# A change to a kernel

A Trainium2 kernel in raw Bass. Each change is traced through the code before it is run; then its result is given, and at the end why.

## The inputs

From the reference program:

~~~python
kernel_name = 'mk_perceiver_d1_seqx_r4_7af2ab'
~~~

The reference program's inputs, by name, type and shape:

~~~text
x: float32 [2, 256, 512]
ctx_1024: float32 [2, 4096, 256]
mask_BxS2_bf1: bool [2, 4096]
L0_xattn_Wq: float32 [512, 2048]
L0_xattn_Wk: float32 [256, 1024]
L0_xattn_Wv: float32 [256, 1024]
L0_xattn_Wo: float32 [2048, 512]
L0_attn_q_w: float32 [512, 512]
L0_attn_q_b: float32 [512]
L0_attn_k_w: float32 [512, 512]
L0_attn_k_b: float32 [512]
L0_attn_v_w: float32 [512, 512]
L0_attn_v_b: float32 [512]
L0_attn_o_w: float32 [512, 512]
L0_attn_o_b: float32 [512]
L0_ffn_gate_w: float32 [512, 8]
L0_ffn_w1: float32 [8, 512, 2048]
L0_ffn_b1: float32 [8, 2048]
L0_ffn_w2: float32 [8, 2048, 512]
L0_ffn_b2: float32 [8, 512]
L0_ffn_wd: float32 [8, 512, 32]
L0_ffn_wu: float32 [8, 32, 512]
L0_ffn_sw1: float32 [512, 2048]
L0_ffn_sb1: float32 [2048]
L0_ffn_sw2: float32 [2048, 512]
L0_ffn_sb2: float32 [512]
L0_ffn_swd: float32 [512, 32]
L0_ffn_swu: float32 [32, 512]
~~~

## The kernel

This version passes the check below. Parts that the changes do not touch are left out, as marked.

~~~python
import concourse.bass as bass
from concourse import mybir
from contextlib import ExitStack
F32 = mybir.dt.float32
F32R = mybir.dt.float32r
BF16 = mybir.dt.bfloat16
U8 = mybir.dt.uint8
U32 = mybir.dt.uint32
ACT = mybir.ActivationFunctionType
ALU = mybir.AluOpType
AX = mybir.AxisListType
P = 128
BANK = 512
B, TQ, D = 2, 256, 512
TT = B * TQ // P
RT = TQ // P
KC = D // P
S, DC = 4096, 256
CC = DC // P
SCH = S // P
SB = S // BANK
H, HKV, HD = 16, 8, 128
GRP = H // HKV
EPS = 1e-5
NEG = -3.0e38
class Tensors:
    def __init__(self, nc, ctx, tag):
        self.nc, self.ctx, self.tag = nc, ctx, tag
    def sb(self, name, shape, dt=F32):
        return self.ctx.enter_context(self.nc.sbuf_tensor(f"{self.tag}_{name}", shape, dt))
    def ps(self, name, shape=(P, BANK), dt=F32):
        return self.ctx.enter_context(self.nc.psum_tensor(f"{self.tag}_{name}", list(shape), dt))
    def sem(self, name):
        return self.ctx.enter_context(self.nc.semaphore(f"{self.tag}_{name}"))
# ... lines 35 to 45 left out
def ln_vector(v, ch, X, out, w, root_ready, var_ready):
    for i in range(TT):
        v.bn_stats(w["stats"][:, i, :], X[:, i, :]).then_inc(ch.sem, 1)
# ... lines 49 to 71 left out
    at = i * KC // RT * D + c % (KC // RT) * D
# ... lines 73 to 78 left out
def queries(nc, x, wq, ctx_in, q_dram, X, ident, prob):
# ... lines 80 to 82 left out
    with ExitStack() as ctx:
# ... lines 84 to 92 left out
        xT_ps, xT_hi, xT_lo, w_hi, w_lo, q_ps, q_done, chain, ctx_ld = (
            t.sem(n) for n in ("xT_ps", "xT_hi", "xT_lo", "w_hi", "w_lo", "q_ps", "q_done", "chain", "ctx_ld"))
# ... lines 95 to 98 left out
        def _(sp):
            for n in range(B):
                sp.dma_start(X[:, n * RT:(n + 1) * RT, :], x[n, :, :].rearrange("(r p) d -> p r d", p=P)).then_inc(x_ld, 16)
            with sp.Fori(0, H // SLOTS) as r:
                for i in range(SLOTS):
                    sp.wait_ge(w_lo, r * SLOTS + (i + 1))
# ... lines 105 to 110 left out
        def _(pool):
# ... lines 112 to 116 left out
        def _(v):
            ch = Chain(v, chain)
            v.sem_inc(w_lo, SLOTS)
            v.wait_ge(x_ld, B * 16)
            ln_vector(v, ch, X, xn, ln, root_ready, var_ready)
# ... lines 122 to 125 left out
            with v.Fori(0, H // SLOTS) as r:
                for i in range(SLOTS):
                    v.wait_ge(w_hi, r * SLOTS + (i + 1))
                    v.tensor_tensor(wl[i % WB][:, :, :], wq_sb[:, i, :, :], wh[i % WB][:, :, :].bitcast(F32), ALU.subtract).then_inc(w_lo, 1)
        @block.scalar
        def _(act):
# ... lines 132 to 141 left out
            def weight_high(r, i):
                act.wait_ge(wq_ld[i], r * 16 + 16)
                act.wait_ge(q_ps, r * SLOTS + (i + 1))
                act.activation(wh[i % WB][:, :, :], wq_sb[:, i, :, :], ACT.Copy).then_inc(w_hi, 1)
# ... lines 146 to 165 left out
        def _(pe):
# ... lines 167 to 174 left out
            with pe.Fori(0, H // SLOTS) as r:
                for i in range(SLOTS):
                    pe.wait_ge(w_lo, r * SLOTS + (SLOTS + i + 1))
                    pe.wait_ge(q_done, r * SLOTS + (i + 1))
                    for n, (w, y, c) in enumerate((w, y, c) for w, y in ((wl, xh), (wh, xl), (wh, xh)) for c in range(KC)):
                        m = pe.matmul(ps[i % QB][:, :], w[i % WB][:, c, :], y[:, c, :], start=n == 0, stop=n == 3 * KC - 1)
                    m.then_inc(q_ps, 1)
def cross(nc, ctx_in, mask, wk, wv, wo, q_dram, v_dram, attn_w, X, ident, prob):
    RING = 4
    QT = GRP * RT
    NC = BANK // P
    KR = 4
# ... lines 187 to 194 stand in the diff
    def ctx_at(n, c):
        return c if n == 0 else (n * 2 + c if n < 2 else 4 + (n - 2) * (CC + NC) + 2 + c)
    def v_at(n, q):
        if n < SB - 2:
            return 4 + n * (CC + NC) + q + (CC if q >= 2 else 0)
# ... lines 200 to 208 stand in the diff
        at = b * PER_BATCH + FIRST + (QT if b else 0)
        if isinstance(g, int) and g == 0:
            return at
        at += SB + QT * SB + (QT if b else 0)
        if isinstance(g, int) and g == 1:
            return at
        at += SB + QT * SB
        return (g - 2) * (SB + QT * SB + QT) + at
    PER_BATCH = FIRST + HKV * (SB + QT * SB) + (HKV - 2) * QT
    LAST = PER_BATCH * B + 4 * QT
    with ExitStack() as ctx:
        t_ = Tensors(nc, ctx, "crs")
        ctxh, ctxl = t_.sb("ctxh", [P, CC, S], F32R), t_.sb("ctxl", [P, CC, S], F32R)
        kh, kl = t_.sb("kh", [P, KR, BANK], F32R), t_.sb("kl", [P, KR, BANK], F32R)
        vraw = t_.sb("vraw", [P, NC, HD])
        vh, vl = t_.sb("vh", [P, VR, NC, HD], F32R), t_.sb("vl", [P, VR, NC, HD], F32R)
        pth, ptl = t_.sb("pth", [P, PT, BANK], F32R), t_.sb("ptl", [P, PT, BANK], F32R)
        more = t_.sb("more", [P, RT, S])
        maskb = t_.sb("maskb", [P, S], BF16)
        qf = t_.sb("qf", [P, GRP, TQ])
        qh, ql = t_.sb("qh", [P, GRP, TQ], F32R), t_.sb("ql", [P, GRP, TQ], F32R)
        wf = t_.sb("wf", [P, CC, HD])
        wh, wl = t_.sb("wh", [P, CC, HD], F32R), t_.sb("wl", [P, CC, HD], F32R)
        wo_sb = t_.sb("wo", [P, GRP, D])
# ... lines 233 to 239 stand in the diff
        def probs(t, start, stop):
            return (prob, more)[t // RT][:, t % RT, start:stop]
        def wv_raw(quad):
            return more[:, :, (0, 3)[quad] * BANK:((0, 3)[quad] + 1) * BANK]
        def v_pair(n):
            return more[:, n // 2 % 2, BANK:3 * BANK].rearrange("p (j r n) -> p j r n", j=4, r=2)
        def v_out(n):
            return v_pair(n)[:, :, n % 2, :]
        mask_u8 = [more[:, r, 4 * BANK:5 * BANK].bitcast(U8) for r in range(2)]
        def wv_part(ring, quad, c):
            return ring[:, quad * CC + c, :]
        ring = [t_.ps(f"ring{i}") for i in range(RING)]
        tp = [t_.ps(f"tp{i}") for i in range(PT)]
        ov = t_.ps("ov")
        names = ("mask_ld", "q_ld", "wk_ld", "wo_ld", "wv_ld", "ring_full", "ring_free", "keys_hi", "q_hi", "q_lo", "w_hi", "w_lo", "v_ld", "v_hi", "v_lo", "max_ready", "p_ready", "pt_full", "pt_hi", "pt_lo",
                 "pv_done", "o_hi", "o_lo", "mask_ok", "inv_chain", "any_chain", "scores_seen")
        s = {n: t_.sem(n) for n in names}
        ctx_ld = [t_.sem(f"ctx_ld{i}") for i in range(2)]
        v_st = [t_.sem(f"v_st{i}") for i in range(VST)]
        block = ctx.enter_context(nc.Block())
        def first_base(b):
# ... lines 261 to 266 stand in the diff
            return b * ((CC + HKV) * SB) + n * CC + c + 1
        def k_count(b, u, n):
            return (b + 1) * (CC * SB) + u * SB + (n + 1)
        def wv_count(b, quad):
            return b * (QUADS + HKV) + quad + 1
        def q_count(b, u):
# ... lines 273 to 278 left out
        def _(sp):
            def keys_weight(j):
                sp.dma_start(wf[:, :, :], wk[:, bass.ds(j * HD, HD)].rearrange("(c p) n -> p c n", p=P)).then_inc(s["wk_ld"], 16)
            def query_load(b, j):
                sp.dma_start(qf[:, :, :], q_dram[bass.ds(j * GRP, GRP), :, b * TQ:(b + 1) * TQ].rearrange("h p n -> p h n")).then_inc(s["q_ld"], 16)
            def output_weight(j):
                sp.dma_start(wo_sb[:, :, :], wo[bass.ds(j * (GRP * HD), GRP * HD), :].rearrange("(h p) d -> p h d", p=P)).then_inc(s["wo_ld"], 16)
            def values_weight(quad):
                sp.dma_start(wv_raw(quad), wv[:, quad * BANK:(quad + 1) * BANK].rearrange("(c p) n -> p c n", p=P)).then_inc(s["wv_ld"], 16)
            def values_load(b, j, n, u):
                if not (isinstance(u, int) and u == 0 and n == 0):
                    sp.wait_ge(s["v_lo"], u * SB + n)
                sp.dma_start(vraw[:, :, :], v_dram[b, bass.ds(j, 1), :, n * NC:(n + 1) * NC, :].rearrange("o p k n -> p (o k) n")).then_inc(s["v_ld"], 16)
            def values_store(b, n, quad, at):
                i = quad * SCH + n
                if n % 2:
                    sp.wait_ge(s["ring_free"], first_base(b) + first_op(b) + at + 1)
# ... lines 296 to 300 left out
            for b in range(B):
                u0 = b * HKV
                if b == 0:
                    values_weight(0)
                    values_weight(1)
                    for r in range(2):
                        sp.dma_start(mask_u8[r], mask[b:b + 1, r * (S // 2):(r + 1) * (S // 2)].to_broadcast([P, S // 2])).then_inc(s["mask_ld"], 16)
# ... lines 308 to 310 left out
                else:
                    sp.wait_ge(s["w_lo"], wo_count(u0 - 2))
                    output_weight(HKV - 1)
                for n in range(SB + V_LAG):
                    if b and n < SB:
                        if n < SB - 1:
                            values_load(b - 1, HKV - 1, n + 1, u0 - 1)
                        sp.wait_ge(s["pt_full"], (u0 - 1) * SCH + (n + 1) * NC)
                        if n == 0:
                            values_weight(0)
                        if n == 3:
                            sp.wait_ge(s["wv_ld"], (b * QUADS + 1) * 16)
# ... lines 323 to 327 left out
                        if n == 4:
                            for r in range(2):
                                sp.dma_start(mask_u8[r], mask[b:b + 1, r * (S // 2):(r + 1) * (S // 2)].to_broadcast([P, S // 2])).then_inc(s["mask_ld"], 16)
# ... lines 331 to 333 left out
                if b:
                    keys_weight(0)
                    sp.wait_ge(s["q_lo"], q_count(b - 1, u0 - 1))
                    query_load(b, 0)
                for n in range(SCH):
                    values_store(b, n, 1, CC * SB + SCH + n)
                values_stored(b)
                values_load(b, 0, 0, u0)
                sp.wait_ge(s["w_lo"], wk_count(u0))
                keys_weight(1)
                sp.wait_ge(s["q_lo"], q_count(b, u0))
                query_load(b, 1)
                if b:
                    sp.wait_ge(s["w_lo"], wo_count(u0 - 1))
                    output_weight(0)
                def group(g, u, first, last):
                    sp.wait_ge(s["w_lo"], wk_count(u + 1))
                    if not last:
                        keys_weight(g + 1)
                    if not first:
                        sp.wait_ge(s["w_lo"], wo_count(u - 1))
                        output_weight(g - 1)
                    for n in range(SB - 1):
                        values_load(b, g - 1, n + 1, u)
                        if n == 2 and not last:
                            sp.wait_ge(s["q_lo"], q_count(b, u + 1))
# ... lines 360 to 365 left out
            sp.wait_ge(s["w_lo"], wo_count(G - 2))
            output_weight(HKV - 1)
            for n in range(SB - 1):
                values_load(B - 1, HKV - 1, n + 1, G - 1)
                if n % 2:
                    i = n // 2
                    sp.wait_ge(s["pt_full"], (G - 1) * SCH + (i + 1) * (2 * NC))
                    raw_weight_load(sp, prob, i, attn_w[i], s["mask_ld"])
            sp.wait_ge(s["mask_ld"], (B * 2 + len(attn_w) * RT) * 16)
        @block.gpsimd
        def _(pool):
            def values_low(u, n):
                pool.wait_ge(s["v_hi"], u * SB + (n + 1))
                nc.gpsimd.tensor_tensor(vl[:, n % VR, :, :], vraw[:, :, :], vh[:, n % VR, :, :].bitcast(F32), ALU.subtract).then_inc(s["v_lo"], 1)
            def output_low(u):
                pool.wait_ge(s["w_hi"], wo_count(u))
                nc.gpsimd.tensor_tensor(wol[:, :, :], wo_sb[:, :, :], woh[:, :, :].bitcast(F32), ALU.subtract).then_inc(s["w_lo"], 1)
            def keys_low(u):
                pool.wait_ge(s["w_hi"], wk_count(u))
                nc.gpsimd.tensor_tensor(wl[:, :, :], wf[:, :, :], wh[:, :, :].bitcast(F32), ALU.subtract).then_inc(s["w_lo"], 1)
            def mask_bias(b):
                pool.wait_ge(s["mask_ld"], (b + 1) * 32)
                for n in range(MASKS):
                    k = S // MASKS
                    nc.gpsimd.tensor_scalar(maskb[:, n * k:(n + 1) * k], mask_u8[n // 2][:, n % 2 * k:(n % 2 + 1) * k],
                                            1.0, -NEG, ALU.subtract, ALU.mult).then_inc(s["mask_ok"], 1)
            def group(u, last=False):
                for n in range(SB):
                    if n < SB - 1:
                        values_low(u, n + 1)
                    elif not last:
# ... lines 397 to 399 left out
                    if n == SB - 2 and not last:
                        keys_low(u + 2)
            for b in range(B):
                if b == 0:
                    mask_bias(0)
                    keys_low(0)
                else:
# ... lines 407 to 411 left out
                    pool.wait_ge(s["ring_free"], PER_BATCH)
                    mask_bias(b)
                    keys_low(b * HKV)
                values_low(b * HKV, 0)
                keys_low(b * HKV + 1)
# ... lines 417 to 426 left out
                if n == 3:
                    output_low(u)
        @block.scalar
        def _(act):
            def exp_piece(u, n, t):
# ... lines 432 to 439 stand in the diff
                    act.wait_ge(s["pv_done"], u * SCH + (k - PT + 1))
                act.activation(pth[:, k % PT, :], tp[k % PT][:, :], ACT.Copy).then_inc(s["pt_hi"], 1)
            def values_high(u, n):
                act.wait_ge(s["v_ld"], u * (SB * 16) + (n + 1) * 16)
                if not (isinstance(u, int) and u == 0 and n < VR):
                    act.wait_ge(s["pv_done"], u * SCH + (n - VR + 1) * NC)
                act.activation(vh[:, n % VR, :, :], vraw[:, :, :], ACT.Copy).then_inc(s["v_hi"], 1)
            def keys_high(R, n, op):
                act.wait_ge(s["ring_full"], R + (k_at(n, op) + 1))
                act.activation(kh[:, n % KR, :], ring[k_at(n, op) % RING][:, :], ACT.Copy).then_inc(s["keys_hi"], 1)
            def keys_weight_high(u):
                act.wait_ge(s["wk_ld"], u * 16 + 16)
                act.activation(wh[:, :, :], wf[:, :, :], ACT.Copy).then_inc(s["w_hi"], 1)
            def query_high(u, R):
                act.wait_ge(s["q_ld"], u * 16 + 16)
                act.wait_ge(s["ring_full"], R)
                act.activation(qh[:, :, :], qf[:, :, :], ACT.Copy).then_inc(s["q_hi"], 1)
            def output_weight_high(u, done):
                act.wait_ge(s["wo_ld"], u * 16 + 16)
                act.wait_ge(s["ring_full"], done)
                act.activation(woh[:, :, :], wo_sb[:, :, :], ACT.Copy).then_inc(s["w_hi"], 1)
            def output_high(u):
                act.wait_ge(s["pv_done"], u * SCH + SCH)
                act.activation(oh, ov[:, :], ACT.Copy).then_inc(s["o_hi"], 1)
            def context_high(b, n, c):
                at = first_op(b) + ctx_at(n, c)
                act.wait_ge(s["ring_full"], first_base(b) + at + 1)
                act.activation(ctxh[:, c, n * BANK:(n + 1) * BANK], ring[at % RING][:, :], ACT.Copy).then_inc(s["keys_hi"], 1)
            def values_weight_high(b, quad):
                act.wait_ge(s["wv_ld"], (b * QUADS + (quad + 1 if b else QUADS)) * 16)
                if b:
                    act.wait_ge(s["ring_full"], first_base(b))
                act.activation(kh[:, quad * CC:(quad + 1) * CC, :], wv_raw(quad), ACT.Copy).then_inc(s["q_hi"], 1)
            def first_part(b):
                u = b * HKV - 1
                for n in range(SB + V_LAG):
                    if b and n == 0:
                        output_high(u - 1)
                        for t in range(QT):
                            exp_piece(u, 0, t)
                    if n == (2 if b else 0):
                        values_weight_high(b, 0)
                    if b and n == 2:
                        output_weight_high(u, first_base(b) + QT)
                    if n == (6 if b else 3):
                        values_weight_high(b, 1)
# ... lines 486 to 519 stand in the diff
                                else:
                                    values_high(u + 1, 0)
                    if 1 <= n <= SB - 3:
                        keys_high(R, n + 2, op)
                    if n == SB - 2 and not last:
                        keys_weight_high(u + 2)
                if not pv:
                    values_high(u + 1, 0)
            for b in range(B):
# ... lines 529 to 535 left out
                group(u0 + HKV - 2, ring_base(b, HKV - 1), True, True, True)
            u = G - 1
            output_high(u - 1)
            for t in range(QT):
                exp_piece(u, 0, t)
            for n in range(SB):
# ... lines 542 to 555 stand in the diff
            def keys_low(b, R, u, n, op):
                v.wait_ge(s["keys_hi"], k_count(b, u, n))
                v.tensor_tensor(kl[:, n % KR, :], ring[k_at(n, op) % RING][:, :], kh[:, n % KR, :].bitcast(F32), ALU.subtract).then_inc(s["ring_free"], 1)
            def scores_out(R, n, t, op):
                at = s_at(n, t, op)
                v.wait_ge(s["ring_full"], R + (at + 1))
                v.sem_inc(s["scores_seen"], 1)
                v.tensor_tensor_reduce(probs(t, n * BANK, (n + 1) * BANK), ring[at % RING][:, :], maskb[:, n * BANK:(n + 1) * BANK],
                                       op0=ALU.add, op1=ALU.max, scale=1.0, scalar=NEG, accum_out=mx[:, t, n:n + 1]).then_inc(s["ring_free"], 1)
            def maxima(R, op):
# ... lines 566 to 572 stand in the diff
                v.wait_ge(s["inv_chain"], u * 3 + 2)
                v.tensor_scalar(rinv[:, :], rinv[:, :], anyv[:, 0:1], None, ALU.mult).then_inc(s["inv_chain"], 1)
            def residual(b, R, at, t, u):
                if t == 0:
                    v.wait_ge(s["inv_chain"], u * 3 + 3)
                if t >= RT:
                    v.wait_ge(s["ring_free"], R + (at - RT + 1))
                v.wait_ge(s["ring_full"], R + (at + 1))
                w = X[:, b * RT + t % RT, :]
                v.scalar_tensor_tensor(w, ring[at % RING][:, :], rinv[:, t:t + 1], w, ALU.mult, ALU.add).then_inc(s["ring_free"], 1)
# ... lines 583 to 585 left out
            def query_low(b, u):
                v.wait_ge(s["q_hi"], q_count(b, u))
                v.tensor_tensor(ql[:, :, :], qf[:, :, :], qh[:, :, :].bitcast(F32), ALU.subtract).then_inc(s["q_lo"], 1)
            def context_low(b, n, c):
                at = first_op(b) + ctx_at(n, c)
                v.wait_ge(s["keys_hi"], ctx_count(b, n, c))
                v.tensor_tensor(ctxl[:, c, n * BANK:(n + 1) * BANK], ring[at % RING][:, :],
                                ctxh[:, c, n * BANK:(n + 1) * BANK].bitcast(F32), ALU.subtract).then_inc(s["ring_free"], 1)
            def values_weight_low(b, quad):
                v.wait_ge(s["q_hi"], wv_count(b, quad))
                v.tensor_tensor(kl[:, quad * CC:(quad + 1) * CC, :], wv_raw(quad), kh[:, quad * CC:(quad + 1) * CC, :].bitcast(F32),
                                ALU.subtract).then_inc(s["q_lo"], 1)
            def values_out(b, i, place):
                at = first_op(b) + place
                if b or i >= 2 * VST:
# ... lines 601 to 610 stand in the diff
                v.tensor_scalar(anyv[:, :], anyv[:, :], 0.0, None, ALU.is_ge).then_inc(s["any_chain"], 1)
                v.wait_ge(s["any_chain"], b * (SB + 2) + SB + 2)
            def first_part(b):
                u = b * HKV - 1
                R = first_base(b)
# ... lines 616 to 623 stand in the diff
                        values_weight_low(b, 1)
# ... lines 625 to 630 stand in the diff
                            for c in range(CC):
                                context_low(b, n - CTX_LAG, c)
                if b:
                    output_low(u)
# ... lines 635 to 657 stand in the diff
                            if n == 0 and t == 0:
                                for i in range(VST):
                                    v.wait_ge(v_st[i], v_stored(b))
                            scores_out(R, n, t, op)
                    if pv and 1 <= n <= SB - 3:
                        keys_low(b, R, u + 1, n + 2, op)
                    if not pv and n <= SB - 4:
                        keys_low(b, R, u + 1, n + 3, op)
                if pv:
# ... lines 667 to 670 left out
            for b in range(B):
                u0 = b * HKV
                first_part(b)
                group(b, u0 - 1, ring_base(b, 0), b > 0, False)
                group(b, u0, ring_base(b, 1), False, True)
                with v.Fori(2, HKV) as g:
# ... lines 677 to 686 stand in the diff
                residual(B - 1, LAST - QT, t, t, u)
        @block.tensor
        def _(pe):
            def free(R, at):
                pe.wait_ge(s["ring_free"], R + (at - RING + 1))
            def project(R, at, t, u):
                if t == 0:
                    pe.wait_ge(s["o_lo"], u + 1)
                    pe.wait_ge(s["w_lo"], wo_count(u))
                free(R, at)
                for n, (o, w) in enumerate(((ol, woh), (oh, wol), (oh, woh))):
                    m = pe.matmul(ring[at % RING][:, :], o[:, t * P:(t + 1) * P], w[:, t // RT, :], start=n == 0, stop=n == 2)
                m.then_inc(s["ring_full"], 1)
            def context_turn(b, n, c):
# ... lines 701 to 703 left out
                if first_base(b) + at >= RING:
                    free(first_base(b), at)
                for q in range(NC):
                    col = n * BANK + q % 2 * DC + c * P
                    m = pe.transpose(ring[at % RING][:, q * P:(q + 1) * P], prob[:, q // 2, col:col + P], ident[:, :])
                m.then_inc(s["ring_full"], 1)
            def values_make(b, k, quad, place):
                at = first_op(b) + place
                if k == 0:
                    pe.wait_ge(s["q_lo"], wv_count(b, quad))
                if quad == 0 and k % NC == 0:
                    pe.wait_ge(s["ring_free"], first_base(b) + first_op(b) + ctx_at(k // NC, CC - 1) + 1)
                free(first_base(b), at)
                for i, (x, w, c) in enumerate((x, w, c) for x, w in ((ctxl, kh), (ctxh, kl), (ctxh, kh)) for c in range(CC)):
                    m = pe.matmul(ring[at % RING][:, :], x[:, c, k * P:(k + 1) * P], wv_part(w, quad, c), start=i == 0, stop=i == 3 * CC - 1)
                m.then_inc(s["ring_full"], 1)
            def keys_make(R, n, op):
                at = k_at(n, op)
                free(R, at)
                cols = slice(n * BANK, (n + 1) * BANK)
                for i, (w, x, c) in enumerate((w, x, c) for w, x in ((wl, ctxh), (wh, ctxl), (wh, ctxh)) for c in range(CC)):
                    m = pe.matmul(ring[at % RING][:, :], w[:, c, :], x[:, c, cols], start=i == 0, stop=i == 3 * CC - 1)
                m.then_inc(s["ring_full"], 1)
            def score(R, n, t, op):
                at = s_at(n, t, op)
                if t == 0:
                    pe.wait_ge(s["ring_free"], R + (k_at(n, op) + 1))
                free(R, at)
                rows = slice(t % RT * P, (t % RT + 1) * P)
                for i, (a, w) in enumerate(((ql, kh), (qh, kl), (qh, kh))):
# ... lines 734 to 741 stand in the diff
                    m = pe.transpose(tp[k % PT][:, t * P:(t + 1) * P], probs(t, k * P, (k + 1) * P), ident[:, :])
                m.then_inc(s["pt_full"], 1)
            def pv(u, k):
                pe.wait_ge(s["pt_lo"], u * SCH + (k + 1))
                if k % NC == 0:
                    pe.wait_ge(s["v_lo"], u * SB + (k // NC + 1))
                if k == 0 and not (isinstance(u, int) and u == 0):
                    pe.wait_ge(s["o_lo"], u)
                for i, (a, w) in enumerate(((vh, ptl), (vl, pth), (vh, pth))):
                    m = pe.matmul(ov[:, :], a[:, k // NC % VR, k % NC, :], w[:, k % PT, :], start=k == 0 and i == 0, stop=k == SCH - 1 and i == 2)
# ... lines 752 to 765 stand in the diff
                            pv(u, k - LAG)
                        if q == 1 and CTX_LAG <= n < SB + CTX_LAG:
                            for c in range(CC):
                                context_turn(b, n - CTX_LAG, c)
                for k in range(SCH):
# ... lines 771 to 786 stand in the diff
                                score(R, n - 1, t, op)
                            if k >= LAG:
                                pv(u, k - LAG)
                        else:
                            if k == 0:
                                pe.wait_ge(s["q_lo"], q_count(b, u + 1))
                            score(R, n, t, op)
                    if pv_too and 1 <= n <= SB - 3:
                        keys_make(R, n + 2, op)
                    if not pv_too and n <= SB - 4:
                        keys_make(R, n + 3, op)
                if pv_too:
                    for t in range(NC):
                        score(R, SB - 1, t, op)
                    for k in range(SCH - LAG, SCH):
                        pv(u, k)
            for b in range(B):
                u0 = b * HKV
                first_part(b)
                group(b, u0 - 1, ring_base(b, 0), b > 0, False)
                group(b, u0, ring_base(b, 1), False, True)
# ... lines 808 to 818 stand in the diff
                project(LAST - QT, t, t, u)
def selfattn(nc, a, X, ident, prob):
    HW = 32
    HC = P // HW
    N = B * KC
    U = N * RT
    BANKS = RT + 1
    with ExitStack() as ctx:
# ... lines 827 to 829 left out
        xh, xl = t.sb("xh", [P, KC, B * TQ], F32R), t.sb("xl", [P, KC, B * TQ], F32R)
# ... lines 831 to 843 left out
        nmax = [t.sb(f"nmax{i}", [P, HC]) for i in range(RT)]
# ... lines 845 to 855 left out
        wo_ld = t.sem("wo_ld")
# ... lines 857 to 861 left out
        def _(sp):
            for j, m in enumerate(("q", "k")):
                sp.dma_start(bias_rows[j * KC:(j + 1) * KC, :], a[f"L0_attn_{m}_b"].rearrange("(c p) -> c p", p=P)).then_inc(s["b_ld"], 16)
            raw_weight_load(sp, prob, 3, a["L0_attn_o_w"], wo_ld)
            for i, n in enumerate(("v", "o")):
                sp.dma_start(vo_bias[:, i, :], a[f"L0_attn_{n}_b"].rearrange("(o d) -> o d", o=1).to_broadcast([P, D])).then_inc(s["vo_ld"], 16)
        @block.gpsimd
        def _(pool):
# ... lines 870 to 877 left out
            nc.gpsimd.tensor_tensor(X[:, :, :], X[:, :, :], vo_bias[:, 1:2, :].to_broadcast([P, TT, D]), ALU.add).then_inc(s["xb_ok"], 1)
            def keys(n, it):
                nc.gpsimd.tensor_copy(ks[it][:, :], kT[:, bass.ds(n, 1), it * P:(it + 1) * P].rearrange("p o j -> p (o j)")).then_inc(s["ks_ok"], 1)
            def values(n, it, first):
                if not first:
                    pool.wait_ge(s["o_ps"], n * RT + (it - 1))
                    pool.sem_inc(s["pool_seen"], 1)
                nc.gpsimd.tensor_copy(vs[it][:, :, :], V[:, bass.ds(n, 1), 0:it + 1, :].rearrange("p o r j -> p (o r) j")).then_inc(s["vs_ok"], 1)
# ... lines 886 to 891 left out
            def steps(n, first, last):
                for it in range(RT):
                    if not last:
# ... lines 895 to 910 left out
        def _(v):
# ... lines 912 to 940 left out
            def scores(n, it):
                J = (it + 1) * P
                for j, (hs, done) in enumerate(parts(n, it)):
# ... lines 944 to 951 left out
                    v.tensor_scalar(nmax[it][:, hs], mx[it][:, hs], -1.0, None, ALU.mult).then_inc(s["max_ok"], 1)
# ... lines 953 to 992 left out
            for i in range(TT):
                v.wait_ge(s["out_ps"], i + 1)
                v.tensor_tensor(X[:, i, :], X[:, i, :], bank[i][:, :], ALU.add).then_inc(s["out_ok"], 1)
        @block.scalar
        def _(act):
# ... lines 998 to 1009 left out
            for c in range(KC):
                act.wait_ge(s["k_ps"], c + 1)
                act.activation(kT.rearrange("p (b c) n -> p c b n", b=B)[:, c], bank[4 + c][:, :].rearrange("p (b n) -> p b n", b=B),
                               ACT.Identity, bias=bias_cols[:, KC + c:KC + c + 1]).then_inc(s["k_ok"], 1)
# ... lines 1014 to 1037 left out
        def _(pe):
            def weight(i):
                w, c = i // KC, i % KC
                if i == 3 * KC:
                    pe.wait_ge(wo_ld, RT * 16)
# ... lines 1043 to 1085 left out
            def values(n, it, first):
                pe.wait_ge(s["cT_ok"], n * BANKS + (2 * it + 1))
                pe.wait_ge(s["vs_ok"], n * RT + (it + 1))
                if not first:
                    pe.wait_ge(s["o_ok"], n * RT + (it - 1))
                for j in range(it + 1):
                    m = pe.matmul(o_ps[it][:, :], vs[it][:, j, :], cT[it][:, j, :], start=j == 0, stop=j == it)
                m.then_inc(s["o_ps"], 1)
# ... lines 1094 to 1118 left out
            for i in range(TT):
                pe.wait_ge(s["o_ok"], (i // RT + 1) * (U // B))
# ... lines 1121 to 1123 left out
def experts(nc, a, out, X, ident):
# ... lines 1125 to 1129 left out
    R = 32
# ... lines 1131 to 1136 left out
    with ExitStack() as ctx:
# ... lines 1138 to 1192 left out
        def _(sp):
# ... lines 1194 to 1225 left out
            for i in range(TT):
                sp.wait_ge(s["c_ok"], E * K * TT - TT + i + 1)
                sp.dma_start(out[i // RT, i % RT * P:(i % RT + 1) * P, :], X[:, i, :]).then_inc(s["stored"], 16)
            sp.wait_ge(s["stored"], TT * 16)
        @block.gpsimd
        def _(pool):
# ... lines 1232 to 1244 left out
            nc.gpsimd.tensor_tensor(X[:, :, :], X[:, :, :], sb2[:, :].unsqueeze(1).to_broadcast([P, TT, D]), ALU.add).then_inc(c, 1)
        @block.vector
        def _(v):
# ... lines 1248 to 1301 left out
            v.tensor_reduce(ids[:, :, :].rearrange("p i k -> p (i k)"), cnt[:, :, :, :].rearrange("p i k e -> p (i k) e"), op=ALU.add, axis=AX.X).then_inc(s["chain"], 1)
# ... lines 1303 to 1328 left out
            for n, i in enumerate(OUT_ORDER):
                v.wait_ge(s["so_ps"], n + 1)
                v.scalar_tensor_tensor(X[:, i, :], bank[2 + i][:, :], 0.2, X[:, i, :], ALU.mult, ALU.add).then_inc(s["so_ok"], 1)
# ... lines 1332 to 1336 left out
            def residual(e):
                for k in range(K):
                    for i in range(TT):
                        n = k * TT + i
                        v.wait_ge(s["c_ps"], e * (K * TT) + (n + 1))
                        v.scalar_tensor_tensor(X[:, i, :], c_ps[n % 2][:, :], topp[:, i, k:k + 1], X[:, i, :], ALU.mult, ALU.add).then_inc(s["c_ok"], 1)
# ... lines 1343 to 1366 left out
        def _(act):
# ... lines 1368 to 1387 left out
            def shared(n, q, early, left):
# ... lines 1389 to 1391 left out
                act.activation(hf[q][:, :], h_ps[q][:, :], ACT.Gelu, bias=b_cols[:, bass.ds(SB1 + n, 1)]).then_inc(s["sh_ok"], 1)
# ... lines 1393 to 1406 left out
            act.activation(prob[:, :, :], lg[:, :, :], ACT.Exp).then_inc(s["exp_ok"], 1)
            act.activation(topp[:, :, :], top[:, :, :], ACT.Exp).then_inc(s["exp_ok"], 1)
# ... lines 1409 to 1457 left out
        def _(pe):
# ... lines 1459 to 1615 left out
def perceiver(nc, a, out):
    q_dram = nc.dram_tensor("q_scratch", [H, HD, B * TQ], F32, kind="Internal").ap()
    v_dram = nc.dram_tensor("v_scratch", [B, HKV, P, SCH, HD], F32, kind="Internal").ap()
    with ExitStack() as ctx:
        t = Tensors(nc, ctx, "all")
        X = t.sb("X", [P, TT, D])
# ... lines 1622 to 1646 left out
~~~

## The check

Each version is built for the chip and then run in the instruction-level simulator with its race detector on. The run must end, and the outputs must be finite and agree with the reference within bounds. A version can fail by a data race, a semaphore race, a deadlock, NaN or inf, wrong values, a read of memory that it has not written, or a refusal by the build. The simulator fills memory that was never written with NaN and refuses most reads of bytes that still belong to an earlier tile.

## Change 1, to the kernel above

~~~diff
--- before.py
+++ after.py
@@ -187,8 +187,13 @@
     VR = 2
     PT = 3
     LAG = 2
+    KEYS_BESIDE = (1, 3)
     QUADS = 2
     VST = 2
+    PIECES = {0: 1, 1: 1, 2: 1, 3: 2, 5: 2, 7: 1}
+    BESIDE = {1: (0,), 2: (1,), 3: (2,), 5: (3, 4), 7: (5, 6)}
+    PIECE_OF = [i for i, k in enumerate(PIECES.values()) for _ in range(k)]
+    NP = len(PIECES)
     MASKS = 4
     G = B * HKV
     CTX_LAG, V_LAG = 2, 4
@@ -200,9 +205,11 @@
         return 4 + (SB - 2) * (CC + NC) + (n - (SB - 2)) * NC + q
     FIRST = CC * SB + SCH * QUADS
     def k_at(n, op):
-        return n if n < 3 else 7 + NC + 5 * (n - 3) - (0 if op else QT)
+        if n < 3:
+            return n + (QT if op and n else 0)
+        return 7 + NC + 5 * (n - 3) - (0 if op else QT)
     def o_at(t):
-        return 3 + t
+        return 1 + t
     def s_at(n, t, op):
         return 7 + NC * n + min(n, SB - 3) + t - (0 if op else QT)
     def ring_base(b, g):
@@ -233,7 +240,7 @@
         woh, wol = t_.sb("woh", [P, GRP, D], F32R), t_.sb("wol", [P, GRP, D], F32R)
         mx = t_.sb("mx", [P, QT, SB])
         nmax = t_.sb("nmax", [P, QT])
-        rs = t_.sb("rs", [P, QT, SB])
+        rs = t_.sb("rs", [P, QT, NP])
         rinv = t_.sb("rinv", [P, QT])
         anyp, anyv = t_.sb("anyp", [P, SB]), t_.sb("anyv", [P, 1])
         oh, ol = pth[:, PT - 1, :], ptl[:, PT - 1, :]
@@ -261,6 +268,8 @@
             return b * PER_BATCH
         def first_op(b):
             return QT if b else 0
+        def high_on_vector(k):
+            return k % NC == NC - 1
         def v_stored(b):
             return (b + 1) * (SCH * QUADS // 2 // VST) * 16
         def ctx_count(b, n, c):
@@ -432,8 +441,14 @@
                 act.wait_ge(s["max_ready"], u + 1)
                 if not (isinstance(u, int) and u == 0):
                     act.wait_ge(s["inv_chain"], u * 3)
-                w = probs(t, n * BANK, (n + 1) * BANK)
-                act.activation(w, w, ACT.Exp, bias=nmax[:, t:t + 1], accum_out=rs[:, t, n:n + 1]).then_inc(s["p_ready"], 1)
+                w = probs(t, n * BANK, (n + PIECES[n]) * BANK)
+                act.activation(w, w, ACT.Exp, bias=nmax[:, t:t + 1], accum_out=rs[:, t, PIECE_OF[n]:PIECE_OF[n] + 1]).then_inc(s["p_ready"], 1)
+            def exp_ahead(u, n, q):
+                for at, blocks in BESIDE.items():
+                    if n in blocks:
+                        chunk = blocks.index(n) * NC + q
+                        if (chunk + 1) % len(blocks) == 0:
+                            exp_piece(u, at, chunk // len(blocks))
             def pt_high(u, k):
                 act.wait_ge(s["pt_full"], u * SCH + (k + 1))
                 if k >= PT:
@@ -486,34 +501,41 @@
                     for q in range(NC):
                         if b and n < SB:
                             pt_high(u, n * NC + q)
-                            if n < SB - 1:
-                                exp_piece(u, n + 1, q)
-                                if q == NC - 1:
-                                    values_high(u, n + 1)
+                            exp_ahead(u, n, q)
+                            if n < SB - 1 and q == NC - 1:
+                                values_high(u, n + 1)
                         if q == 1 and CTX_LAG <= n < SB + CTX_LAG:
                             for c in range(CC):
                                 context_high(b, n - CTX_LAG, c)
                 if b:
                     output_high(u)
             def group(u, R, op, pv, last=False):
-                if op:
-                    if pv:
-                        output_high(u - 1)
-                for n in range(3):
-                    if pv:
+                if not pv:
+                    query_high(u + 1, R)
+                    for n in range(3):
+                        keys_high(R, n, op)
+                elif op:
+                    exp_piece(u, 0, 0)
+                    output_high(u - 1)
+                    for t in range(1, QT):
+                        exp_piece(u, 0, t)
+                    keys_high(R, 0, op)
+                else:
+                    for n in range(3):
                         exp_piece(u, 0, n)
-                    keys_high(R, n, op)
-                if pv:
+                        keys_high(R, n, op)
                     exp_piece(u, 0, 3)
-                query_high(u + 1, R)
                 for n in range(SB):
                     if n == 2 and pv:
                         output_weight_high(u, R + (o_at(QT - 1) + 1) if op else R)
                     for q in range(NC):
                         if pv:
                             pt_high(u, n * NC + q)
-                            if n < SB - 1:
-                                exp_piece(u, n + 1, q)
+                            exp_ahead(u, n, q)
+                            if n == 0 and op and q in KEYS_BESIDE:
+                                keys_high(R, KEYS_BESIDE.index(q) + 1, op)
+                            if n == 0 and q == NC - 1:
+                                query_high(u + 1, R)
                             if q == NC - 1:
                                 if n < SB - 1:
                                     values_high(u, n + 1)
@@ -542,14 +564,19 @@
                 if n == 2:
                     output_weight_high(u, LAST - QT)
                 for q in range(NC):
-                    pt_high(u, n * NC + q)
-                    if n < SB - 1:
-                        exp_piece(u, n + 1, q)
-                        if q == NC - 1:
-                            values_high(u, n + 1)
+                    if not high_on_vector(n * NC + q):
+                        pt_high(u, n * NC + q)
+                    exp_ahead(u, n, q)
+                    if n < SB - 1 and q == NC - 1:
+                        values_high(u, n + 1)
             output_high(u)
         @block.vector
         def _(v):
+            def pt_split(u, k):
+                v.wait_ge(s["pt_full"], u * SCH + (k + 1))
+                v.wait_ge(s["pv_done"], u * SCH + (k - PT + 1))
+                v.tensor_copy(pth[:, k % PT, :], tp[k % PT][:, :]).then_inc(s["pt_hi"], 1)
+                pt_low(u, k)
             def pt_low(u, k):
                 v.wait_ge(s["pt_hi"], u * SCH + (k + 1))
                 v.tensor_tensor(ptl[:, k % PT, :], tp[k % PT][:, :], pth[:, k % PT, :].bitcast(F32), ALU.subtract).then_inc(s["pt_lo"], 1)
@@ -566,7 +593,7 @@
                 v.wait_ge(s["ring_free"], R + (s_at(SB - 1, QT - 1, op) + 1))
                 v.tensor_reduce(nmax[:, :], mx[:, :, :], op=ALU.max, axis=AX.X, negate=True).then_inc(s["max_ready"], 1)
             def inverse(u):
-                v.wait_ge(s["p_ready"], u * (QT * SB) + QT * SB)
+                v.wait_ge(s["p_ready"], u * (QT * NP) + QT * NP)
                 v.tensor_reduce(rinv[:, :], rs[:, :, :], op=ALU.add, axis=AX.X).then_inc(s["inv_chain"], 1)
                 v.wait_ge(s["inv_chain"], u * 3 + 1)
                 v.reciprocal(rinv[:, :], rinv[:, :]).then_inc(s["inv_chain"], 1)
@@ -601,10 +628,11 @@
                     v.wait_ge(v_st[i // 2 % VST], v_stored(b - 1) + i // (2 * VST) * 16)
                 v.wait_ge(s["ring_full"], first_base(b) + at + 1)
                 v.tensor_copy(v_out(i), ring[at % RING][:, :].rearrange("p (j n) -> p j n", j=4)).then_inc(s["ring_free"], 1)
+            def any_part(b, n):
+                if n == 0:
+                    v.wait_ge(s["mask_ok"], (b + 1) * MASKS)
+                v.tensor_reduce(anyp[:, n:n + 1], maskb[:, n * BANK:(n + 1) * BANK], op=ALU.max, axis=AX.X).then_inc(s["any_chain"], 1)
             def any_valid(b):
-                v.wait_ge(s["mask_ok"], (b + 1) * MASKS)
-                for n in range(SB):
-                    v.tensor_reduce(anyp[:, n:n + 1], maskb[:, n * BANK:(n + 1) * BANK], op=ALU.max, axis=AX.X).then_inc(s["any_chain"], 1)
                 v.wait_ge(s["any_chain"], b * (SB + 2) + SB)
                 v.tensor_reduce(anyv[:, :], anyp[:, :], op=ALU.max, axis=AX.X).then_inc(s["any_chain"], 1)
                 v.wait_ge(s["any_chain"], b * (SB + 2) + SB + 1)
@@ -616,8 +644,6 @@
                 for n in range(SB + V_LAG):
                     if b and n == 0:
                         output_low(u - 1)
-                        for t in range(QT):
-                            residual(b - 1, R, t, t, u - 1)
                     if n == (2 if b else 0):
                         values_weight_low(b, 0)
                     if n == (6 if b else 3):
@@ -625,6 +651,9 @@
                     for q in range(NC):
                         if b and n < SB:
                             pt_low(u, n * NC + q)
+                        if b and n == 0 and q < 2:
+                            for t in range(2 * q, 2 * q + 2):
+                                residual(b - 1, R, t, t, u - 1)
                         if n >= V_LAG:
                             values_out(b, (n - V_LAG) * NC + q, v_at(n - V_LAG, q))
                         if q == 1 and CTX_LAG <= n < SB + CTX_LAG:
@@ -635,23 +664,31 @@
                     inverse(u)
                 for i in range(SCH):
                     values_out(b, SCH + i, CC * SB + SCH + i)
-                    if i == SCH // 2:
-                        if b:
-                            v.wait_ge(s["inv_chain"], u * 3 + 3)
-                        any_valid(b)
+                    if i >= SCH // 2 and i % 2 == 0:
+                        any_part(b, (i - SCH // 2) // 2)
+                if b:
+                    v.wait_ge(s["inv_chain"], u * 3 + 3)
+                any_valid(b)
             def group(b, u, R, op, pv):
+                if not pv:
+                    query_low(b, u + 1)
                 if op and pv:
                     output_low(u - 1)
-                for n in range(3):
-                    keys_low(b, R, u + 1, n, op)
+                keys_low(b, R, u + 1, 0, op)
                 if op:
                     for t in range(QT):
                         residual(b if pv else b - 1, R, o_at(t), t, u - 1 if pv else u)
-                query_low(b, u + 1)
+                if not (op and pv):
+                    for n in range(1, 3):
+                        keys_low(b, R, u + 1, n, op)
                 for n in range(SB):
                     for t in range(NC):
                         if pv:
                             pt_low(u, n * NC + t)
+                            if n == 0 and op and t in KEYS_BESIDE:
+                                keys_low(b, R, u + 1, KEYS_BESIDE.index(t) + 1, op)
+                            if n == 0 and t == NC - 1:
+                                query_low(b, u + 1)
                             if n >= 1:
                                 scores_out(R, n - 1, t, op)
                         else:
@@ -677,10 +714,14 @@
                     group(b, g + (u0 - 1), ring_base(b, g), True, True)
             u = G - 1
             output_low(u - 1)
-            for t in range(QT):
-                residual(B - 1, LAST - 2 * QT, t, t, u - 1)
             for k in range(SCH):
-                pt_low(u, k)
+                if k < 2:
+                    for t in range(2 * k, 2 * k + 2):
+                        residual(B - 1, LAST - 2 * QT, t, t, u - 1)
+                if high_on_vector(k):
+                    pt_split(u, k)
+                else:
+                    pt_low(u, k)
             output_low(u)
             inverse(u)
             for t in range(QT):
@@ -734,8 +775,8 @@
                     m = pe.matmul(ring[at % RING][:, :], a[:, t // RT, rows], w[:, n % KR, :], start=i == 0, stop=i == 2)
                 m.then_inc(s["ring_full"], 1)
             def turn(u, k):
-                if k % NC == 0:
-                    pe.wait_ge(s["p_ready"], u * (QT * SB) + (k // NC + 1) * QT)
+                if k % NC == 0 and k // NC in PIECES:
+                    pe.wait_ge(s["p_ready"], u * (QT * NP) + (PIECE_OF[k // NC] + 1) * QT)
                 if k >= PT:
                     pe.wait_ge(s["pt_lo"], u * SCH + (k - PT + 1))
                 for t in range(QT):
@@ -752,14 +793,14 @@
                 m.then_inc(s["pv_done"], 1)
             def first_part(b):
                 u = b * HKV - 1
-                if b:
-                    for t in range(QT):
-                        project(first_base(b), t, t, u - 1)
                 for n in range(SB + V_LAG):
                     for q in range(NC):
                         k = n * NC + q
                         if b and n < SB:
                             turn(u, k)
+                        if b and n == 0 and q < 2:
+                            for t in range(2 * q, 2 * q + 2):
+                                project(first_base(b), t, t, u - 1)
                         if n >= V_LAG:
                             values_make(b, (n - V_LAG) * NC + q, 0, v_at(n - V_LAG, q))
                         if b and LAG <= k < SCH + LAG:
@@ -771,16 +812,20 @@
                     values_make(b, k, 1, CC * SB + SCH + k)
             def group(b, u, R, op, pv_too):
                 pe.wait_ge(s["w_lo"], wk_count(u + 1))
-                for n in range(3):
-                    keys_make(R, n, op)
+                keys_make(R, 0, op)
                 if op:
                     for t in range(QT):
                         project(R, o_at(t), t, u - 1 if pv_too else u)
+                if not (op and pv_too):
+                    for n in range(1, 3):
+                        keys_make(R, n, op)
                 for n in range(SB):
                     for t in range(NC):
                         k = n * NC + t
                         if pv_too:
                             turn(u, k)
+                            if n == 0 and op and t in KEYS_BESIDE:
+                                keys_make(R, KEYS_BESIDE.index(t) + 1, op)
                             if n == 1 and t == 0:
                                 pe.wait_ge(s["q_lo"], q_count(b, u + 1))
                             if n >= 1:
@@ -808,11 +853,12 @@
                 with pe.Fori(2, HKV) as g:
                     group(b, g + (u0 - 1), ring_base(b, g), True, True)
             u = G - 1
-            for t in range(QT):
-                project(LAST - 2 * QT, t, t, u - 1)
             for k in range(SCH + LAG):
                 if k < SCH:
                     turn(u, k)
+                if k < 2:
+                    for t in range(2 * k, 2 * k + 2):
+                        project(LAST - 2 * QT, t, t, u - 1)
                 if k >= LAG:
                     pv(u, k - LAG)
             for t in range(QT):
~~~

### Trace

1. The diff, hunk by hunk.
 - Constants: `KEYS_BESIDE`, `PIECES`, `BESIDE`, `PIECE_OF`, `NP`.
 - `k_at`/`o_at`: ring positions of keys 1, 2 and of the projections.
 - `rs` shrinks to `[P, QT, NP]`.
 - `high_on_vector(k)`: true for k % 4 == 3.
 - `exp_piece` covers one or two blocks of `prob`/`more`; `exp_ahead` issues pieces.
 - ScalarE `first_part`, `group` and tail are reordered; the tail skips `pt_high` for some k.
 - VectorE gains `pt_split` (writes `pth`, increments `pt_hi`); `inverse` counts NP; `any_part` splits the mask reduction; residuals, keys and `query_low` move.
 - TensorE: `turn` waits on pieces; projections and keys move.

2. Ring positions. Does each position have one producer, in issue order? With op true, `k_at` gives 0, 5, 6 and `o_at` gives 1..4; `s_at(0,0,True)` = 7. TensorE issues keys 0, projections 1..4, then either keys 1, 2 directly (not pv) or keys at t=1 and t=3 of n=0 (pv), then scores from 7. With op false the keys are 0, 1, 2 and scores start at 7-4 = 3. VectorE frees in the same order: `keys_low` 0, residuals 1..4, `keys_low` 1 and 2. Contiguous.

3. Exp pieces. `PIECES.values()` = 1,1,1,2,2,1, so `PIECE_OF` = [0,1,2,3,3,4,4,5] and NP = 6.
 - `exp_ahead` at n=0,1,2 issues pieces at 1,2,3, one t per q.
 - At n=3,4 chunks 0..7 with two blocks give (chunk+1) % 2 == 0, so t = 0..3 for piece 5; n=5,6 do the same for piece 7.
 - Per unit that is 6*4 = 24 increments of `p_ready`, matching `QT * NP`.
 - `turn` at k=12 waits for (3+1)*4 = 16; block 4 needs no wait because piece 3 covers blocks 3 and 4. At k=20 it waits for 20, at k=28 for 24.
 - Every `rs` column is written before `inverse` reads it.

4. Wide pieces against the reuse of `more`. Could `wv_raw(1)` (block 3) or `mask_u8` (block 4) arrive before the exps? SP waits for `pt_full` past block n; those turns follow piece 3. The exp is already finished by then.

5. Projections moved beside turns. `oh` is `pth[:, 2, :]`, so could chunk 2 overwrite it early? Projections 0..3 are issued with k=0 and k=1, before `turn(u, 2)`. `pt_high(u,2)` waits `pt_full` for chunk 2, and the Trainium skill's TensorE page states that matmuls start and complete in program order. So the reads of `oh` are over; `ptl` slot 2 is written later still, behind `pt_hi`. Chunks 0 and 1 use slots 0 and 1 and leave slot 2 alone.

6. Cycle check in `group` with op and pv. ScalarE does exp 0, `output_high(u-1)`, the remaining exps, keys 0. VectorE does `output_low(u-1)`, `keys_low` 0, residuals. `project` waits `o_lo`, which comes from that `output_low`. The keys at t=1 need `pt_high(1)` first on ScalarE and `pt_low(1)` first on VectorE; TensorE issues turn 1 before that key. `query_high` waits `ring_full` R, meaning all older operations are over; it is issued at q=3 and `query_low` at t=3, while TensorE asks for `q_lo` only at n=1. In the not-pv case both query steps come first and need only older work. No cycle is found.

7. `any_part`: i = 16, 18, ..., 30 gives n = 0..7, eight increments; `any_valid` then waits for SB = 8 within b*10. The `mask_ok` wait comes at n=0, before the first read of `maskb`. The count agrees.

8. `pt_split`. Operands: VectorE `tensor_copy` from fp32 PSUM to SBUF `pth`, which is legal. Is the write into slot k % 3 safe? For k=3 it waits `pv_done` >= u*32 + 1, so pv 0 has read slot 0. For k=7 it waits 5, so pv 4, the previous user of slot 1, is over. Neighbouring ScalarE reads go to another `tp` bank.

9. The count in `pt_hi`. Until now only ScalarE incremented it, in chunk order, so k+1 meant chunks 0..k are split. In the tail VectorE increments it for k = 3, 7, ..., 31 and ScalarE for the others. Is ScalarE's increment for chunk k+1 ordered after VectorE's for chunk k? Take k = 3, base u*32.
 - VectorE: waits `pt_full` >= 4 and `pv_done` >= 1, issues the copy with its increment, then `pt_low` waits `pt_hi` >= 4.
 - ScalarE skips chunk 3, then issues `pt_high(u,4)`, which waits `pt_full` >= 5 and `pv_done` >= 4-3+1 = 2.
 - `pt_full` 5 is turn 4, which waits `pt_lo` >= 4-3+1 = 2. On TensorE the order is turn 3, pv 1, turn 4, and pv 1 waits `pt_lo` >= 2 and gives `pv_done` 2.
 Nothing here requires `pt_lo` 4 or the copy of chunk 3. `exp_ahead` between them waits on `max_ready` and `inv_chain`, both from older work.

10. Consequence. After chunks 0, 1, 2 `pt_hi` is 3. ScalarE's chunk 4 can raise it to 4 before the VectorE copy of chunk 3 finishes, and the wait `pt_hi >= 4` in `pt_low(u,3)` is then met by the wrong increment. `pt_low` reads `pth` slot 0, which that copy writes. The Trainium skill's VectorE page says program order on that engine does not make such a read-after-write safe without a semaphore. The same pattern returns at k = 7, ..., 27; at k = 31 ScalarE has no following chunk.

11. Other waits on `pt_hi`: `pt_low(u,2)` asks for 3, and ScalarE delivers 0, 1, 2 in order before 4, so it is sound; `pt_low(u,4)` asks for 5, which needs both. Only the wait inside `pt_split` is ambiguous.

12. Weighing. Ring positions, exp counts, mask counts and the moved projections hold. The fault is `pt_hi`, incremented by two unordered engines, with a wait that either increment can satisfy. Values may still come out right if the copy finishes first, yet the missing order is in the program itself. The data race on `pth` follows from the same ambiguity and ranks behind it. The forecast is a semaphore race in the last unit.

Verdict before the run: it fails with a semaphore race (chance of passing: 5 in 100).

### Result

The version failed with a semaphore race.

~~~text
SemaphoreRace: Activation (I-3137) increments semaphore 140:crs_pt_hi from 484 to 485 and is not ordered after DVE (I-5251)'s wait for it >= 484, which can be met by DVE (I-5249) (incremented it to 484) and also by this update: on hardware the wait may pass after either.
~~~

## Trying a fix

Steps 9 and 10 found it: DVE (I-5249) is the `pt_split` copy of chunk 3, I-5251 its `pt_low` behind the wait for 484 = 15*32 + 4, and Activation (I-3137) chunk 4, raising `pt_hi` to 485. ScalarE's first chunk after each VectorE chunk must wait for that copy.

~~~diff
--- before.py
+++ after.py
@@ -566,4 +566,6 @@
                 for q in range(NC):
                     if not high_on_vector(n * NC + q):
+                        if n and high_on_vector(n * NC + q - 1):
+                            act.wait_ge(s["pt_hi"], u * SCH + n * NC + q)
                         pt_high(u, n * NC + q)
                     exp_ahead(u, n, q)
~~~

ScalarE's increment for chunks 4, 8, ..., 28 now follows every increment counted by the preceding `pt_low` wait, and VectorE's next copy already follows its own wait on ScalarE's last chunk. Counts stay unchanged. A deadlock is the new risk, but copy k needs only `turn` k and `pv` k-3, with their exponentials and values issued before the new wait. A hidden fault in the moved projections or keys remains possible. Chance of passing: 90 in 100.

The patched version passed the check.

The passing run confirms the added order and the absence of a deadlock in the simulator; the patched version was not run on a chip. The patch cures the fault. It gives up the overlap of ScalarE's chunk k+1 with VectorE's copy of chunk k. The forecast's "needs only `turn` k and `pv` k-3" is false: VectorE first issues `pt_low` k-1, which waits for ScalarE's chunk k-1, already issued.

## Why change 1 failed

The message names the rule in part: an increment that could also meet a wait is safe when it is ordered after that wait. It is equally safe when it is ordered after the increments that the wait counted, which is the order the patch supplies. It races only when it is ordered after neither. Before the change only ScalarE incremented `pt_hi`, in chunk order, so the count named the chunk.

A chip could be harmed: `pt_low` reads `pth` straight after the VectorE copy, and the Trainium skill's VectorE page measures such a read as stale without a semaphore.

The trace in hindsight. The trace's forecast was right for the right cause; steps 9 and 10 decided it.

Step 11 is false in part; what it says of `pt_low(u,2)` holds. `pt_low(u,4)` asks for 5, "which needs both": in the failing version ScalarE's chunk 5 needs only `pt_full` 6, `pv_done` 3 and so `pt_lo` 3. Chunks 0, 1, 2, 4 and 5 can therefore make 5 without the copy of chunk 3. "Only the wait inside `pt_split` is ambiguous" is false for the same reason. The new wait before chunk 4 closes both.

The second fault, the race on `pth`, was not reported separately; the patched version lacks it, because `pt_low(u,3)` can now pass only once the copy has incremented `pt_hi`. The patched version keeps the ring, exp, mask and projection changes, which settles those doubts for the check.

To carry over. When part of a loop's work moves to a second engine that increments the same semaphore, check whether the first engine's next increment can meet a wait meant for the second's; equal totals do not show which work is finished.
